# A change to a kernel

A Trainium2 kernel in Tile for eight cores. Each change is traced through the code before it is run; then its result is given, and at the end why.

## The inputs

From the reference program:

~~~python
kernel_name = 'mk_sandwich_d1_jaxref_r8_494994'
~~~

The reference program's inputs, by name, type and shape, before any split over the cores:

~~~text
L0_attn_x: bfloat16 [4, 1024, 128]
L0_attn_w_down_q: bfloat16 [64, 128]
L0_attn_w_down_kv: bfloat16 [64, 128]
L0_attn_w_up_q: bfloat16 [1024, 64]
L0_attn_w_up_k: bfloat16 [1024, 64]
L0_attn_w_up_v: bfloat16 [1024, 64]
L0_attn_w_out: bfloat16 [128, 1024]
L0_attn_ln_scale: bfloat16 [128]
L0_attn_ln_bias: bfloat16 [128]
L0_ffn_router_kernel_DE: bfloat16 [128, 8]
L0_ffn_kernel_gating_EDF: bfloat16 [8, 128, 256]
L0_ffn_kernel_up_EDF: bfloat16 [8, 128, 256]
L0_ffn_kernel_down_EFD: bfloat16 [8, 256, 128]
~~~

## The kernel

This version passes the check below.

~~~python
import numpy as np
from concourse import bass, mybir
dt = mybir.dt
F16, BF, F32 = dt.float16, dt.bfloat16, dt.float32
ACT = mybir.ActivationFunctionType
ALU = mybir.AluOpType
PSUM = bass.MemoryType.PSUM
EPS = 1e-5
NJ = 4
OWN_POS = [0, 1, 6, 7]
PAR_POS = [2, 3, 4, 5]
SEGS = [(256, 256), (0, 128), (128, 128), (512, 256), (768, 256)]
def input_shard_spec():
    return {"L0_attn_x": (("core_a", "core_b"), None, None)}
def _tables():
    inv = 1.0 / 10000.0 ** (np.arange(0, 64, 2, dtype=np.float32) / 64)
    fr = np.outer(np.arange(1024, dtype=np.float32), inv)
    cos = np.concatenate([np.cos(fr), np.cos(fr)], -1)[:, ::2].T
    sin = np.concatenate([np.sin(fr), np.sin(fr)], -1)[:, ::2].T
    C = np.concatenate([cos, cos, cos, cos], 0)
    S = np.concatenate([-sin, sin, -sin, sin], 0)
    tab = np.stack([C, S], 1)
    rope = np.zeros((2, 128, 2, 1024), np.float32)
    for half in range(2):
        for t in range(4):
            own = half * 512 + 4 * np.arange(128) + t
            par = (1 - half) * 512 + 4 * np.arange(128) + t
            rope[half, :, :, OWN_POS[t] * 128 : OWN_POS[t] * 128 + 128] = tab[:, :, own]
            rope[half, :, :, PAR_POS[t] * 128 : PAR_POS[t] * 128 + 128] = tab[:, :, par]
    perm = np.zeros((128, 256), np.float32)
    for h in range(2):
        for i in range(32):
            for two in range(2):
                row = h * 64 + 2 * i + two
                perm[row, h * 64 + two * 32 + i] = 1
                perm[row, 128 + h * 64 + (1 - two) * 32 + i] = 1
    cst = np.concatenate([np.eye(128, dtype=np.float32), perm], 1)
    return rope.astype(np.float16), cst.astype(np.float16)
def kernel(tc, ins, outs):
    nc = tc.nc
    pre = "L0_attn_"
    out = outs[0]
    rope_np, cst_np = _tables()
    rope_d = nc.inline_tensor(rope_np, name="rope_tab")
    cst_d = nc.inline_tensor(cst_np, name="cst_tab")
    x_d = ins[pre + "x"]
    import contextlib
    st = contextlib.ExitStack()
    with st:
        cp = st.enter_context(tc.tile_pool(name="const", bufs=1))
        wp = st.enter_context(tc.tile_pool(name="work", bufs=4))
        pS = st.enter_context(tc.tile_pool(name="pS", bufs=2, space=PSUM))
        pO = st.enter_context(tc.tile_pool(name="pO", bufs=1, space=PSUM))
        pM = st.enter_context(tc.tile_pool(name="pM", bufs=2, space=PSUM))
        pY = st.enter_context(tc.tile_pool(name="pY", bufs=1, space=PSUM))
        snd = [cp.tile([128, 2, 128], F16, name=f"snd{k}") for k in range(2)]
        rcv = [cp.tile([128, 8, 256], F16, name=f"rcv{k}") for k in range(2)]
        mine = cp.tile([128, 4, 128], BF, name="mine")
        PIECES = [(0, 1), (1, 1), (2, 1), (3, 1)]
        STORES = [(0, 1), (1, 1), (2, 2)]
        every_t = [cp.tile([128, 8, n * 128], BF, name=f"every{t}") for t, n in STORES]
        okm = cp.tile([1, 8], F32, name="okm")
        oks = cp.tile([1, 8, 8], F32, name="oks")
        every = [every_t[0][:], every_t[1][:], every_t[2][:, :, 0:128], every_t[2][:, :, 128:256]]
        main = st.enter_context(contextlib.ExitStack())
        cc = main.enter_context(
            tc.collective(
                replica_groups=[list(range(8))],
                shared_outs=[r[:] for r in rcv] + [e[:] for e in every_t] + [oks[:]],
                sems=7,
            )
        )
        main.enter_context(tc.manual_schedule())
        def mm(o, l, r, start=True, stop=True, **kw):
            return nc.tensor.matmul(o, l, r, start=start, stop=stop, **kw)
        def bank(tag="m", dtype=F32):
            if tag == "m":
                return pM.tile([128, 512 if dtype == F32 else 1024], dtype, name="bm", tag="m")
            return {"Y": Y, "pt": Y[:, 256:512].bitcast(F16), "ptb": Y[:, 256:512].bitcast(BF), "ao": Y[:, 128:256], "py": Y[:, 0:128]}[tag]
        Y = pY.tile([128, 512], F32, name="Y")
        held = set()
        def lock(name):
            while name in held:
                yield "hop"
            held.add(name)
        pid = nc.sync.partition_id()
        half = nc.sync.snap(pid & 1)
        ppid = nc.gpsimd.partition_id()
        ph = nc.gpsimd.snap(1 - (ppid & 1))
        pr = nc.s_assert_within(ppid >> 1, 0, 3)
        x_sb = cp.tile([128, 8, 128], BF, name="x_sb")
        cst = cp.tile([128, 384], F16, name="cst")
        rope = cp.tile([128, 2, 1024], F16, name="rope")
        xo = x_d[0, bass.ds(half * 512, 512), :].rearrange("(p t) d -> p t d", t=4)
        xp = x_d[0, bass.ds((1 - half) * 512, 512), :].rearrange("(p t) d -> p t d", t=4)
        nc.sync.dma_start(out=x_sb[:, 0:2, :], in_=xo[:, 0:2, :])
        nc.sync.dma_start(out=x_sb[:, 2:4, :], in_=xp[:, 0:2, :])
        epsh = cp.tile([128, 1], F32, name="epsh")
        nc.vector.memset(epsh[:], float(EPS * EPS / (1.0 + EPS)))
        dummy = cp.tile([128, 1], F32, name="dummy")
        wdn = cp.tile([128, 128], BF, name="wdn")
        nc.scalar.dma_start(out=cst[:], in_=cst_d[:, :])
        nc.scalar.dma_start(out=wdn[0:64, :], in_=ins[pre + "w_down_q"][:, :])
        nc.scalar.dma_start(out=wdn[64:128, :], in_=ins[pre + "w_down_kv"][:, :])
        nc.scalar.activation(dummy[:], epsh[:], ACT.Sqrt)
        sbr = cp.tile([1, 2, 128], BF, name="sbr")
        nc.gpsimd.dma_start(out=sbr[:, 0, :], in_=ins[pre + "ln_scale"][:].unsqueeze(0))
        nc.gpsimd.dma_start(out=sbr[:, 1, :], in_=ins[pre + "ln_bias"][:].unsqueeze(0))
        wqk = cp.tile([128, 4, 128], BF, name="wqk")
        nc.sync.dma_start(out=wqk[:, :, 0:64], in_=ins[pre + "w_up_q"][bass.ds(half * 512, 512), :].rearrange("(t p) c -> p t c", p=128))
        nc.sync.dma_start(out=wqk[:, :, 64:128], in_=ins[pre + "w_up_k"][bass.ds(half * 512, 512), :].rearrange("(t p) c -> p t c", p=128))
        nc.sync.dma_start(out=x_sb[:, 4:6, :], in_=xp[:, 2:4, :])
        nc.sync.dma_start(out=x_sb[:, 6:8, :], in_=xo[:, 2:4, :])
        for a in range(2):
            nc.sync.dma_start(
                out=rope[:, :, 512 * a : 512 * a + 512],
                in_=rope_d[bass.ds(half, 1), :, :, 512 * a : 512 * a + 512].rearrange("o p a b -> p (o a) b"),
            )
        one = cp.tile([1, 1], BF, name="one")
        nc.vector.memset(one[:], 1.0)
        cka = cp.tile([128, 8, 65], F16, name="cka")
        ident = cst[:, 0:128]
        perm = cst[:, 128:384]
        identb = cp.tile([128, 128], BF, name="identb")
        nhalf = cp.tile([128, 4], F32, name="nhalf")
        wv = cp.tile([128, 4, 128], BF, name="wv")
        wT = [cp.tile([128, 4, 256], BF, name=f"wT{s}") for s in range(2)]
        kT = [cp.tile([128, 1024], F16, name=f"kT{j}") for j in range(NJ)]
        qT = [cp.tile([128, 4, 2, 256], F16, name=f"qT{j}") for j in range(NJ)]
        nc.vector.memset(wT[0][64:128], 0.0)
        nc.vector.memset(wT[1][0:64], 0.0)
        nc.gpsimd.memset(nhalf[:], -0.5)
        ones = cp.tile([128, 1], F16, name="ones")
        nc.gpsimd.memset(ones[:], 1.0)
        nc.gpsimd.memset(cka[:, :, 64:65], 1.0)
        def zero(j, e):
            e.memset(qT[j][64:128, :, 0, :], 0.0)
            e.memset(qT[j][0:64, :, 1, :], 0.0)
        zero(0, nc.vector)
        zero(1, nc.gpsimd)
        wdT = cp.tile([128, 128], F16, name="wdT")
        sbf = cp.tile([128, 2], F32, name="sbf")
        bet = cp.tile([128, 1], F32, name="bet")
        wdTu = cp.tile([128, 128], BF, name="wdTu")
        sb2 = cp.tile([128, 2], BF, name="sb2")
        wps = {}
        warm_t = pS.tile([128, 1024], F32, name="S")
        def warm(n):
            for k in range(n):
                mm(warm_t[:, 512 * (k % 2) : 512 * (k % 2) + 384], ident, cst[:])
        def down_weight():
            ps = wps["d"] = bank("m")
            mm(ps[:, 0:128], wdn[:], ident)
            warm(6)
            for k in range(2):
                mm(ps[:, 384 + k : 385 + k], sbr[:, k, :], one[:])
            nc.scalar.copy(wdTu[:], ps[:, 0:128])
            nc.vector.tensor_copy(sbf[:], ps[:, 384:386])
            nc.vector.tensor_scalar(wdT[:], ps[:, 0:128], sbf[:, 0:1], float((1.0 + EPS) ** -0.5), ALU.mult, ALU.mult)
            nc.vector.tensor_copy(sb2[:], ps[:, 384:386])
        def down_bias():
            mm(wps["d"][:, 256:257], wdTu[:], sb2[:, 1:2])
        def up_mm(j2):
            ps = wps[j2] = bank("m")
            for k in range(2):
                mm(ps[:, k * 256 : k * 256 + 256], wqk[:, 2 * j2 + k, :], perm)
        def up_copy(j2, s):
            r = slice(64 * s, 64 * s + 64)
            nc.scalar.copy(wT[s][r, 2 * j2 : 2 * j2 + 2, :].rearrange("p a b -> p (a b)"), wps[j2][r, :])
        bsx = cp.tile([128, 8, 6], F32, name="bsx")
        mvx = cp.tile([128, 8, 2], F32, name="mvx")
        rh = cp.tile([128, 8], F32, name="rh")
        ry = cp.tile([128, 8], F32, name="ry")
        nbx = cp.tile([128, 4], F32, name="nbx")
        xn = cp.tile([128, 8, 128], F16, name="xn")
        xnT = cp.tile([128, 1024], F16, name="xnT")
        cT = cp.tile([128, 1024], F16, name="cT")
        def g_stats(g):
            for i in range(4 * g, 4 * g + 4):
                nc.vector.bn_stats(bsx[:, i, :], x_sb[:, i, :])
            for i in range(4 * g, 4 * g + 4):
                nc.vector.bn_aggr(mvx[:, i, :], bsx[:, i, :])
            s = slice(4 * g, 4 * g + 4)
            if g == 0:
                nc.scalar.activation(rh[:, s], mvx[:, s, 1], ACT.Sqrt, bias=epsh[:, 0:1])
                nc.vector.reciprocal(rh[:, s], rh[:, s])
            else:
                nc.vector.tensor_scalar(rh[:, s], mvx[:, s, 1], epsh[:, 0:1], None, ALU.add)
                nc.gpsimd.tensor_tensor(rh[:, s], rh[:, s], nhalf[:, 0:4], ALU.pow)
        def g_norm(g):
            for i in range(4 * g, 4 * g + 4):
                if g == 1:
                    nc.scalar.activation(xn[:, i, :], x_sb[:, i, :], ACT.Identity, bias=nbx[:, i - 4 : i - 3], scale=rh[:, i : i + 1])
                    continue
                nc.vector.tensor_scalar(xn[:, i, :], x_sb[:, i, :], mvx[:, i, 0:1], rh[:, i : i + 1], ALU.subtract, ALU.mult)
        def g_trans(g):
            pt = bank("pt")
            for i in range(4 * g, 4 * g + 4):
                nc.tensor.transpose(pt[:, (i % 4) * 128 : (i % 4) * 128 + 128], xn[:, i, :], ident)
            if g == 0:
                nc.scalar.copy(xnT[:, 0:512], pt)
            else:
                nc.vector.tensor_copy(xnT[:, 512:1024], pt)
        def g_lat(g):
            sl = slice(512 * g, 512 * g + 512)
            pc = bank("m")
            mm(pc[:], wdT[:], xnT[:, sl])
            if g == 0:
                nc.scalar.activation(cT[:, sl], pc[:], ACT.Identity, bias=bet[:, 0:1])
            else:
                nc.vector.tensor_scalar(cT[:, sl], pc[:], bet[:, 0:1], None, ALU.add)
        def g_cka(g):
            pt = bank("pt")
            for i in range(4):
                c0 = 512 * g + i * 128
                nc.tensor.transpose(pt[:, i * 128 : i * 128 + 128], cT[:, c0 : c0 + 128], ident)
            nc.vector.tensor_copy(cka[:, 4 * g : 4 * g + 4, 0:64], pt[:, 0:512].rearrange("p (t c) -> p t c", t=4)[:, :, 64:128])
        ntag = [0]
        def unit(j, isk, u, eng=None, tags=("m", "m", "Y")):
            isk = int(isk)
            cs = slice(256 * u, 256 * u + 256)
            p = bank(tags[ntag[0] % len(tags)])
            ntag[0] += 1
            for s in range(2):
                mm(p[:, 256 * s : 256 * s + 256], wT[isk][:, j, 128 * s : 128 * s + 128], cT[:, cs])
            t = wp.tile([128, 2, 256], F16, name="rp", bufs=8)
            nc.vector.tensor_mul(t[:], p[:].rearrange("p (s c) -> p s c", s=2), rope[:, :, cs])
            e = eng or nc.gpsimd
            e2 = eng or (nc.vector if len(tags) > 1 else nc.gpsimd)
            if isk:
                e.tensor_add(kT[j][:, cs], t[:, 0, :], t[:, 1, :])
            else:
                for h in range(2):
                    r = slice(64 * h, 64 * h + 64)
                    (e, e2)[h].tensor_add(qT[j][r, u, h, :], t[r, 0, :], t[r, 1, :])
        rl_all = cp.tile([128, 8, 8], F32, name="rl_all")
        blocks = []
        for si, (q0, C) in enumerate(SEGS):
            for j in range(NJ):
                nb = 4 if C == 256 else 2
                for b in range(nb):
                    blocks.append((si, q0, C, j, b, nb))
        Sb, Pb, Ob, Onb = {}, {}, {}, {}
        def QK(i):
            if i >= len(blocks):
                return
            si, q0, C, j, b, nb = blocks[i]
            S = Sb[i] = pS.tile([128, 1024], F32, name="S")
            nk = 512 // C
            u, o = q0 // 256, q0 % 256
            for kk in range(nk):
                kt = b * nk + kk
                mm(S[:, kk * 2 * C : kk * 2 * C + 2 * C], kT[j][:, kt * 128 : kt * 128 + 128], qT[j][:, u, :, o : o + C])
        def EXP(i):
            P = Pb[i] = wp.tile([128, 1024], BF, name="P")
            nc.scalar.activation(P[:], Sb.pop(i)[:], ACT.Exp, scale=0.125)
        def PV(i):
            si, q0, C, j, b, nb = blocks[i]
            nk, nq = 512 // C, C // 128
            P = Pb.pop(i)
            if b == 0:
                Ob[0] = pO.tile([128, 512], F32, name="O")
            Ov = Ob[0][:, 0 : 2 * nq * 66].rearrange("p (h t c) -> p h t c", h=2, t=nq)
            for kk in range(nk):
                kt = b * nk + kk
                for h in range(2):
                    for t in range(nq):
                        mm(
                            Ov[:, h, t, 0:65],
                            P[:, (2 * kk + h) * C + t * 128 : (2 * kk + h) * C + t * 128 + 128],
                            cka[:, kt, :],
                            start=(kt == 0 and h == 0 and t == 0),
                            stop=(kt == 7 and h == 1 and t == nq - 1),
                            skip_group_check=True,
                        )
            if b == nb - 1:
                if j == 0:
                    Onb[si] = wp.tile([128, nq, 512], F16, name="On", bufs=3)
                On = Onb[si]
                t0 = q0 // 128
                rl = rl_all[:, t0 : t0 + nq, 2 * j : 2 * j + 2].rearrange("p t h -> p h t")
                nc.vector.reciprocal(rl, Ov[:, :, :, 64])
                nc.vector.tensor_tensor(
                    On[:, :, j * 128 : j * 128 + 128].rearrange("p t (h c) -> p h t c", h=2),
                    Ov[:, :, :, 0:64],
                    rl.unsqueeze(3).to_broadcast([128, 2, nq, 64]),
                    ALU.mult,
                )
        wo = cp.tile([128, 512], BF, name="wo")
        M = cp.tile([128, 4, 128], F16, name="M")
        wr = cp.tile([128, 8], BF, name="wr")
        wg = cp.tile([128, 8, 256], BF, name="wg")
        wu = cp.tile([128, 8, 256], BF, name="wu")
        wdw = cp.tile([128, 8, 2, 128], BF, name="wdw")
        def late_loads():
            for t in (wo[0:1, 0:1], wr[0:1, 0:1], wg[0:1, 0, 0:1], wu[0:1, 0, 0:1], wdw[0:1, 0, 0, 0:1]):
                nc.vector.tensor_copy(t, cT[0:1, 1023:1024])
            nc.sync.dma_start(out=wo[:], in_=ins[pre + "w_out"][:, bass.ds(half * 512, 512)])
            wv_d = ins[pre + "w_up_v"][bass.ds(half * 512, 512), :].rearrange("(t h p) c -> h p t c", h=2, p=64)
            nc.sync.dma_start(out=wv[0:64, :, 0:64], in_=wv_d[0])
            nc.sync.dma_start(out=wv[64:128, :, 64:128], in_=wv_d[1])
            nc.sync.dma_start(out=wr[:], in_=ins["L0_ffn_router_kernel_DE"][:, :])
            nc.sync.dma_start(out=wg[:], in_=ins["L0_ffn_kernel_gating_EDF"][:, :, :].rearrange("e d f -> d e f"))
            nc.sync.dma_start(out=wu[:], in_=ins["L0_ffn_kernel_up_EDF"][:, :, :].rearrange("e d f -> d e f"))
            nc.sync.dma_start(out=wdw[:], in_=ins["L0_ffn_kernel_down_EFD"][:, :, :].rearrange("e (a p) d -> p e a d", p=128))
        y_sb = cp.tile([128, 4, 128], F32, name="y_sb")
        H = "hop"
        def build_M():
            woT = cp.tile([128, 4, 128], BF, name="woT")
            yield from lock("Y")
            for k in range(4):
                nc.tensor.transpose(bank("ptb")[:, k * 128 : k * 128 + 128], wo[:, k * 128 : k * 128 + 128], identb[:])
            yield H
            nc.vector.tensor_copy(woT[:].rearrange("p a b -> p (a b)"), bank("ptb"))
            yield H
            held.discard("Y")
            ps = bank("m")
            for k in range(4):
                mm(ps[:, k * 128 : k * 128 + 128], wv[:, k, :], woT[:, k, :])
            nc.vector.tensor_copy(M[:].rearrange("p a b -> p (a b)"), ps[:])
        xc = cp.tile([128, 2, 128], F32, name="xc")
        vx2 = cp.tile([128, 2], F32, name="vx2")
        x1m = cp.tile([128, 2, 128], F32, name="x1m")
        def make_xc():
            for t in range(2):
                i = OWN_POS[2 + t]
                nc.gpsimd.tensor_scalar(xc[:, t, :], x_sb[:, i, :], mvx[:, i, 0:1], None, ALU.subtract)
            nc.gpsimd.tensor_scalar(vx2[:], mvx[:, 6:8, 1], 1.0 + EPS, None, ALU.add)
        def make_y(ts):
            for t in ts:
                i = OWN_POS[t]
                nc.gpsimd.tensor_scalar(ry[:, t : t + 1], mvx[:, i, 1:2], EPS, None, ALU.add)
                nc.gpsimd.tensor_tensor(ry[:, t : t + 1], ry[:, t : t + 1], nhalf[:, 0:1], ALU.pow)
                nc.gpsimd.tensor_scalar(y_sb[:, t, :], x_sb[:, i, :], mvx[:, i, 0:1], ry[:, t : t + 1], ALU.subtract, ALU.mult)
        def late_units():
            for j in range(NJ):
                yield from lock("Y")
                unit(j, False, 3, tags=("Y",))
                yield H
                held.discard("Y")
        def out_proj(On, t, mid=None):
            yield from lock("Y")
            pt = bank("pt")
            for j in range(NJ):
                nc.tensor.transpose(pt[:, j * 128 : j * 128 + 128], On[:, t, j * 128 : j * 128 + 128], ident)
            yield H
            OnT = wp.tile([128, 4, 128], F16, name="OnT")
            nc.vector.tensor_copy(OnT[:].rearrange("p a b -> p (a b)"), pt[:])
            if mid:
                mid()
            yield H
            ao_ps = bank("ao")
            for j in range(NJ):
                mm(ao_ps[:, 0:128], OnT[:, j, :], M[:, j, :], start=(j == 0), stop=(j == NJ - 1))
            yield H
        sent = set()
        def send_partial(On, k):
            yield from lock("Y")
            pt = Y[:].bitcast(F16)
            for t in range(2):
                for j in range(NJ):
                    nc.tensor.transpose(pt[:, (4 * t + j) * 128 : (4 * t + j) * 128 + 128], On[:, t, j * 128 : j * 128 + 128], ident)
            yield H
            OnT = wp.tile([128, 8, 128], F16, name="OnT2", bufs=1)
            nc.vector.tensor_copy(OnT[:].rearrange("p a b -> p (a b)"), pt)
            yield H
            yield H
            for t in range(2):
                for j in range(NJ):
                    mm(Y[:, t * 128 : t * 128 + 128], OnT[:, 4 * t + j, :], M[:, j, :], start=(j == 0), stop=(j == NJ - 1))
            yield H
            nc.vector.tensor_copy(snd[k][:].rearrange("p t d -> p (t d)"), Y[:, 0:256])
            held.discard("Y")
            yield H
            sent.add(k)
            inc = cc.remote_dma_broadcast_einops(rcv[k][:], snd[k][:].rearrange("p t d -> p (t d)"), remote_sem=cc.sems[k], repeat="R p f -> S p R f")
            cc.wait_inc(cc.sems[k], inc, acquire=[rcv[k][:]])
        def add_partial(yr, t, n):
            r = rcv[t // 2][:].rearrange("p (a b) f -> p a b f", b=2)
            c = (t % 2) * 128
            rv = r[:, bass.ds(pr, 1), bass.ds(ph, 1), c : c + n * 128]
            y3 = y_sb[:, t : t + n, :].rearrange("p t d -> p (t d)")
            nc.gpsimd.tensor_add(yr[:].rearrange("p t d -> p (t d)").unsqueeze(1).unsqueeze(1), y3.unsqueeze(1).unsqueeze(1), rv)
        def publish(k):
            t, n = PIECES[k]
            sem = cc.sems[2 + k]
            inc = cc.remote_dma_broadcast_einops(every[k], mine[:, t : t + n, :].rearrange("p t d -> p (t d)"), remote_sem=sem, repeat="R p f -> S p R f")
            cc.wait_inc(sem, inc, acquire=[every[k]])
        def store(k):
            t, n = STORES[k]
            ov = out[:, :, :].flatten_outer_dims().rearrange("(r p t) d -> p r t d", r=8, p=128)
            nc.sync.dma_start(out=ov[:, :, t : t + n, :], in_=every_t[k][:].rearrange("p r (t d) -> p r t d", t=n))
        def ln_rstd(src, res, hops=True):
            bs = wp.tile([128, 6], F32, name="bs")
            mv = wp.tile([128, 2], F32, name="mv", bufs=8)
            r = wp.tile([128, 1], F32, name="r", bufs=8)
            nc.vector.bn_stats(bs[:], src)
            yield 200
            nc.vector.bn_aggr(mv[:], bs[:])
            yield 100
            nc.vector.tensor_scalar(r[:], mv[:, 1:2], EPS, None, ALU.add)
            nc.gpsimd.tensor_tensor(r[:], r[:], nhalf[:, 0:1], ALU.pow)
            res[:] = [mv[:, 0:1], r[:]]
            if hops:
                yield H
                yield H
        def tail(On, ti, t):
            yr = wp.tile([128, 1, 128], F32, name="yr")
            yield from out_proj(On, ti, lambda: add_partial(yr, t, 1))
            ao = wp.tile([128, 128], F32, name="ao")
            nc.vector.tensor_add(ao[:], bank("ao"), yr[:, 0, :])
            held.discard("Y")
            yield 200
            yield from tail_rest(ao, t, mine, lambda: publish(t))
        def tail_rest(ao, t, dest, done):
            st_ = []
            yield from ln_rstd(ao[:], st_, False)
            x1 = wp.tile([128, 128], F32, name="x1")
            nc.gpsimd.tensor_scalar(x1[:], ao[:], st_[0], st_[1], ALU.subtract, ALU.mult)
            nc.gpsimd.tensor_add(x1[:], x1[:], x_sb[:, OWN_POS[t], :])
            yield H
            yield H
            yield H
            yield from ln_rstd(x1[:], st_)
            th = wp.tile([128, 128], F16, name="th")
            nc.vector.tensor_scalar(th[:], x1[:], st_[0], st_[1], ALU.subtract, ALU.mult)
            yield H
            yield from lock("Y")
            pt = bank("pt")
            nc.tensor.transpose(pt[:, 0:128], th[:], ident)
            yield H
            tT = wp.tile([128, 128], F16, name="tT")
            nc.vector.tensor_copy(tT[:], pt[:, 0:128])
            yield H
            mm(bank("ao")[:, 0:8], tT[:], wr[:])
            W = wp.tile([128, 8], F32, name="W")
            def router():
                lg = wp.tile([128, 8], F32, name="lg")
                nc.vector.tensor_copy(lg[:], bank("ao")[:, 0:8])
                held.discard("Y")
                yield 70
                srt = wp.tile([128, 8], F32, name="srt")
                nc.vector.max(srt[:], lg[:])
                yield 70
                nm = wp.tile([128, 1], F32, name="nm")
                nc.vector.tensor_scalar(nm[:], srt[:, 0:1], -1.0, None, ALU.mult)
                yield H
                ex = wp.tile([128, 8], F32, name="ex")
                sm = wp.tile([128, 1], F32, name="sm")
                nc.scalar.activation(ex[:], srt[:], ACT.Exp, bias=nm[:, 0:1], accum_out=sm[:, 0:1])
                yield H
                d = wp.tile([128, 1], F32, name="d")
                nc.vector.reciprocal(sm[:], sm[:])
                yield 70
                nc.vector.scalar_tensor_tensor(d[:], ex[:, 1:2], -1.0, sm[:], ALU.add, ALU.mult)
                yield H
                tt = wp.tile([128, 1], F32, name="tt")
                nc.scalar.activation(tt[:], d[:], ACT.Tanh, scale=-0.5)
                yield H
                w2 = wp.tile([128, 2], F32, name="w2")
                W2 = wp.tile([128, 8], F32, name="W2")
                nc.vector.tensor_scalar(w2[:, 0:1], tt[:], -0.25, 0.25, ALU.mult, ALU.add)
                nc.vector.tensor_scalar(w2[:, 1:2], tt[:], 0.5, None, ALU.mult)
                yield 140
                nc.vector.tensor_scalar(W2[:], lg[:], srt[:, 1:2], w2[:, 0:1], ALU.is_ge, ALU.mult)
                nc.vector.tensor_scalar(W[:], lg[:], srt[:, 0:1], w2[:, 1:2], ALU.is_equal, ALU.mult)
                yield 140
                nc.vector.tensor_add(W[:], W[:], W2[:])
                yield H
                state["w"] = True
            state = {}
            bg.append(router())
            yield from lock("experts")
            acc = wp.tile([128, 128], F32, name="acc")
            pgu, tg, hh = {}, {}, {}
            for e in range(9):
                if e < 8:
                    p = pgu[e] = bank("m")
                    for f in range(2):
                        mm(p[:, f * 128 : f * 128 + 128], wg[:, e, f * 128 : f * 128 + 128], tT[:])
                    for f in range(2):
                        mm(p[:, 256 + f * 128 : 384 + f * 128], wu[:, e, f * 128 : f * 128 + 128], tT[:])
                    tg[e] = wp.tile([128, 256], F16, name="tg")
                    nc.scalar.activation(tg[e][:], p[:, 0:256], ACT.Tanh, scale=0.5)
                if e >= 1:
                    p, t_ = pgu.pop(e - 1), tg.pop(e - 1)
                    nc.vector.scalar_tensor_tensor(t_[:], t_[:], 1.0, p[:, 0:256], ALU.add, ALU.mult)
                    yield 330
                    hh[e - 1] = wp.tile([128, 256], F16, name="hh", bufs=9)
                    nc.vector.tensor_mul(hh[e - 1][:], t_[:], p[:, 256:512])
                    yield 330
                yield H
            while not state.get("w"):
                yield H
            pys = []
            acc1 = wp.tile([128, 128], F32, name="acc1")
            for a in range(3):
                if a < 2:
                    pys.append(bank("m"))
                    for n in range(4 * a, 4 * a + 4):
                        for f in range(2):
                            mm(pys[a][:, (n % 4) * 128 : (n % 4) * 128 + 128], hh[n][:, f * 128 : f * 128 + 128], wdw[:, n, f, :], start=(f == 0), stop=(f == 1))
                if a > 0:
                    for n in range(4 * a - 4, 4 * a):
                        py = pys[a - 1][:, (n % 4) * 128 : (n % 4) * 128 + 128]
                        ac = (acc, acc1)[n % 2]
                        if n < 2:
                            nc.vector.tensor_scalar(ac[:], py, W[:, n : n + 1], None, ALU.mult)
                        else:
                            nc.vector.scalar_tensor_tensor(ac[:], py, W[:, n : n + 1], ac[:], ALU.mult, ALU.add)
                        yield 263
                if a == 1:
                    held.discard("experts")
                if a < 2:
                    yield H
            nc.vector.tensor_add(acc[:], acc[:], acc1[:])
            yield H
            yield from ln_rstd(acc[:], st_, False)
            nc.gpsimd.tensor_scalar(acc[:], acc[:], st_[0], st_[1], ALU.subtract, ALU.mult)
            nc.gpsimd.tensor_add(dest[:, t, :], acc[:], x1[:])
            done()
        OnTl = cp.tile([128, 2, 4, 128], F16, name="OnTl")
        yr = cp.tile([128, 2, 128], F32, name="yr2")
        def early_last(On):
            while 1 not in sent:
                yield H
            add_partial(yr, 2, 2)
            yield from lock("Y")
            pt = Y[:].bitcast(F16)
            for t in range(2):
                for j in range(NJ - 1):
                    nc.tensor.transpose(pt[:, t * 512 + j * 128 : t * 512 + j * 128 + 128], On[:, t, j * 128 : j * 128 + 128], ident)
            yield H
            nc.vector.tensor_copy(OnTl[:, :, 0:3, :].rearrange("p t a b -> p t (a b)"), pt.rearrange("p (t c) -> p t c", t=2)[:, :, 0:384])
            held.discard("Y")
        def last_tail(On):
            V = nc.vector
            while early in bg:
                run_bg(1000)
            nc.scalar.activation(dummy[:], epsh[:], ACT.Silu)
            pt = bank("m", F16)
            for t in range(2):
                nc.tensor.transpose(pt[:, t * 128 : t * 128 + 128], On[:, t, 384:512], ident)
            V.tensor_copy(OnTl[:, :, 3, :], pt[:, 0:256].rearrange("p (t c) -> p t c", t=2))
            for t in range(2):
                for j in range(NJ):
                    mm(Y[:, t * 128 : t * 128 + 128], OnTl[:, t, j, :], M[:, j, :], start=(j == 0), stop=(j == NJ - 1))
            run_bg(1000)
            ao = cp.tile([128, 2, 128], F32, name="ao2")
            V.tensor_add(ao[:].rearrange("p t d -> p (t d)"), Y[:, 0:256], yr[:].rearrange("p t d -> p (t d)"))
            def ln2(src, name):
                bs = cp.tile([128, 2, 6], F32, name=name + "b")
                mv = cp.tile([128, 2, 2], F32, name=name + "m")
                r = cp.tile([128, 2], F32, name=name + "r")
                for t in range(2):
                    V.bn_stats(bs[:, t, :], src[:, t, :])
                for t in range(2):
                    V.bn_aggr(mv[:, t, :], bs[:, t, :])
                V.tensor_scalar(r[:], mv[:, :, 1], EPS, None, ALU.add)
                nc.gpsimd.tensor_tensor(r[:], r[:], nhalf[:, 0:2], ALU.pow)
                return mv, r
            def norm2(dst, src, mr):
                mv, r = mr
                for t in range(2):
                    V.tensor_scalar(dst[:, t, :], src[:, t, :], mv[:, t, 0:1], r[:, t : t + 1], ALU.subtract, ALU.mult)
            warm = pS.tile([128, 1024], F32, name="S")
            for k in range(18):
                mm(warm[:, (k % 2) * 512 : (k % 2) * 512 + 512], ident, xnT[:, 0:512])
            x1 = cp.tile([128, 2, 128], F32, name="x12")
            cj = cp.tile([128, 2, 128], F32, name="cj")
            cov = cp.tile([128, 2], F32, name="cov")
            mv1, r1 = ln2(ao, "l1")
            run_bg(1000)
            for t in range(2):
                V.tensor_tensor_reduce(cj[:, t, :], ao[:, t, :], xc[:, t, :], 2.0 / 128.0, 0.0, ALU.mult, ALU.add, cov[:, t : t + 1])
            v2 = cp.tile([128, 2], F32, name="v2")
            r2 = cp.tile([128, 2], F32, name="r2")
            V.scalar_tensor_tensor(v2[:], r1[:], -EPS, cov[:], ALU.mult, ALU.add)
            for t in range(2):
                V.scalar_tensor_tensor(v2[:, t : t + 1], v2[:, t : t + 1], r1[:, t : t + 1], vx2[:, t : t + 1], ALU.mult, ALU.add)
            nc.gpsimd.tensor_tensor(r2[:], v2[:], nhalf[:, 0:2], ALU.pow)
            norm2(x1, ao, (mv1, r1))
            V.tensor_add(x1[:], x1[:], xc[:])
            th = cp.tile([128, 2, 128], F16, name="th2")
            for t in range(2):
                V.tensor_scalar(th[:, t, :], x1[:, t, :], r2[:, t : t + 1], None, ALU.mult)
            guard_rows()
            run_bg(1000)
            pt = bank("pt")
            for t in range(2):
                nc.tensor.transpose(pt[:, t * 128 : t * 128 + 128], th[:, t, :], ident)
            tT = cp.tile([128, 256], F16, name="tT2")
            V.tensor_copy(tT[:], pt[:, 0:256])
            while bg:
                run_bg(1000)
            pl = Y[:, 0:16]
            for t in range(2):
                mm(pl[:, 8 * t : 8 * t + 8], tT[:, t * 128 : t * 128 + 128], wr[:])
            sg, pu = {}, {}
            def gates(k):
                pg = pS.tile([128, 1024], F32, name="S")
                for e in (2 * k, 2 * k + 1):
                    for f in range(2):
                        c = (e % 2) * 512 + f * 256
                        mm(pg[:, c : c + 256], wg[:, e, f * 128 : f * 128 + 128], tT[:])
                sg[k] = wp.tile([128, 1024], F16, name="sg")
                for h in range(2):
                    nc.scalar.activation(sg[k][:, 512 * h : 512 * h + 512], pg[:, 512 * h : 512 * h + 512], ACT.Silu)
            def ups(e):
                p = pu[e] = bank("m")
                for f in range(2):
                    mm(p[:, f * 256 : f * 256 + 256], wu[:, e, f * 128 : f * 128 + 128], tT[:])
            lg = cp.tile([128, 2, 8], F32, name="lg2")
            srt = cp.tile([128, 2, 8], F32, name="srt2")
            ex = cp.tile([128, 2, 8], F32, name="ex2")
            dn = cp.tile([128, 2, 8], F32, name="dn2")
            sm = cp.tile([128, 2], F32, name="sm2")
            d = cp.tile([128, 2], F32, name="d2")
            tt = cp.tile([128, 2], F32, name="tt2")
            w2 = cp.tile([128, 2, 2], F32, name="w22")
            W = cp.tile([128, 2, 8], F32, name="W2")
            W2 = cp.tile([128, 2, 8], F32, name="W22")
            hh, py = {}, {}
            def mul(e):
                hh[e] = wp.tile([128, 512], F16, name="hh2", bufs=8)
                V.tensor_mul(hh[e][:], sg[e // 2][:, (e % 2) * 512 : (e % 2) * 512 + 512], pu[e][:])
            def down(e):
                if e % 2 == 0:
                    py["b"] = pO.tile([128, 512], F32, name="O") if e % 4 == 0 else Y
                p = py[e] = py["b"][:, (e % 2) * 256 : (e % 2) * 256 + 256]
                for t in range(2):
                    for f in range(2):
                        mm(p[:, t * 128 : t * 128 + 128], hh[e][:, f * 256 + t * 128 : f * 256 + t * 128 + 128], wdw[:, e, f, :], start=(f == 0), stop=(f == 1))
            acc = cp.tile([128, 2, 128], F32, name="acc2")
            accp = cp.tile([128, 2, 128], F32, name="accp")
            bs3 = cp.tile([128, 2, 6], F32, name="bs3")
            mv3 = cp.tile([128, 2, 2], F32, name="mv3")
            r3 = cp.tile([128, 2], F32, name="r3")
            def add(e, t):
                p = py[e][:, t * 128 : t * 128 + 128]
                if e == 0:
                    V.tensor_scalar(acc[:, t, :], p, W[:, t, 0:1], None, ALU.mult)
                else:
                    V.scalar_tensor_tensor(acc[:, t, :], p, W[:, t, e : e + 1], acc[:, t, :], ALU.mult, ALU.add)
            def aw(e):
                w = accp if e == 1 else wp.tile([128, 2, 128], F32, name="aw")
                for t in range(2):
                    nc.scalar.mul(w[:, t, :], py[e][:, t * 128 : t * 128 + 128], W[:, t, e : e + 1])
                if e != 1:
                    for t in range(2):
                        nc.gpsimd.tensor_add(accp[:, t, :], accp[:, t, :], w[:, t, :])
            for t in range(2):
                nc.gpsimd.tensor_scalar(x1m[:, t, :], x1[:, t, :], mvx[:, OWN_POS[2 + t], 0:1], None, ALU.add)
            gates(0)
            V.tensor_copy(lg[:].rearrange("p t e -> p (t e)"), pl)
            for t in range(2):
                V.max(srt[:, t, :], lg[:, t, :])
            V.tensor_tensor(ex[:], srt[:], srt[:, :, 0:1].to_broadcast([128, 2, 8]), ALU.subtract)
            nc.scalar.activation(ex[:], ex[:], ACT.Tanh, scale=0.5)
            ups(0)
            guard_count(pO.tile([128, 512], F32, name="O"))
            ups(1)
            gates(1)
            mul(0)
            V.tensor_scalar(dn[:], ex[:], -1.0, 1.0, ALU.mult, ALU.add)
            ups(2)
            mul(1)
            V.reciprocal(dn[:], dn[:])
            ups(3)
            gates(2)
            mul(2)
            V.scalar_tensor_tensor(ex[:], ex[:], 1.0, dn[:], ALU.add, ALU.mult)
            ups(4)
            mul(3)
            V.reduce_sum(sm[:], ex[:], axis=mybir.AxisListType.X)
            ups(5)
            V.reciprocal(sm[:], sm[:])
            down(0)
            V.scalar_tensor_tensor(d[:], ex[:, :, 1], -1.0, sm[:], ALU.add, ALU.mult)
            nc.scalar.activation(tt[:], d[:], ACT.Tanh, scale=-0.5)
            gates(3)
            V.tensor_tensor(W2[:], lg[:], srt[:, :, 1:2].to_broadcast([128, 2, 8]), ALU.is_ge)
            V.tensor_tensor(W[:], lg[:], srt[:, :, 0:1].to_broadcast([128, 2, 8]), ALU.is_equal)
            mul(4)
            down(1)
            ups(6)
            V.tensor_scalar(w2[:, :, 0], tt[:], -0.5, 0.5, ALU.mult, ALU.add)
            V.tensor_tensor(W[:], W[:], tt[:].unsqueeze(2).to_broadcast([128, 2, 8]), ALU.mult)
            V.tensor_tensor(W2[:], W2[:], w2[:, :, 0:1].to_broadcast([128, 2, 8]), ALU.mult)
            mul(5)
            V.tensor_add(W[:], W[:], W2[:])
            down(2)
            down(3)
            ups(7)
            aw(1)
            add(0, 0)
            mul(6)
            add(0, 1)
            down(4)
            mul(7)
            down(5)
            guard_send()
            aw(3)
            add(2, 0)
            add(2, 1)
            down(6)
            aw(5)
            down(7)
            for e in (4, 6, 7):
                for t in range(2):
                    add(e, t)
            for t in range(2):
                V.tensor_add(acc[:, t, :], acc[:, t, :], accp[:, t, :])
            for t in range(2):
                V.bn_stats(bs3[:, t, :], acc[:, t, :])
            for t in range(2):
                V.bn_aggr(mv3[:, t, :], bs3[:, t, :])
            for t in range(2):
                V.tensor_scalar(r3[:, t : t + 1], mv3[:, t, 1:2], EPS, None, ALU.add)
                nc.gpsimd.tensor_tensor(r3[:, t : t + 1], r3[:, t : t + 1], nhalf[:, 0:1], ALU.pow)
            for t in range(2):
                V.tensor_scalar(acc[:, t, :], acc[:, t, :], mv3[:, t, 0:1], r3[:, t : t + 1], ALU.subtract, ALU.mult)
                V.tensor_add(mine[:, 2 + t, :], acc[:, t, :], x1m[:, t, :])
                publish(2 + t)
        RANGE = (1e-30, 1e30)
        okt = cp.tile([128, 64], F32, name="okt")
        okf = cp.tile([128, 64], F16, name="okf")
        bad = cp.tile([1, 1], F32, name="bad")
        badi = cp.tile([1, 1], dt.int32, name="badi")
        def guard_rows():
            rl = rl_all[:].rearrange("p a b -> p (a b)")
            nc.vector.tensor_scalar(okt[:], rl, RANGE[0], RANGE[1], ALU.max, ALU.min)
            nc.vector.tensor_tensor(okf[:], okt[:], rl, ALU.is_equal)
        def guard_count(ps):
            mm(ps[0:1, 0:64], ones[:], okf[:])
            nc.vector.reduce_sum(okm[:], ps[0:1, 0:64].rearrange("p (a b) -> p a b", a=8), axis=mybir.AxisListType.X)
        def guard_send():
            sem = cc.sems[6]
            inc = cc.remote_dma_broadcast_einops(oks[:], okm[:], remote_sem=sem, repeat="R p f -> S p R f")
            cc.wait_inc(sem, inc, acquire=[oks[:]])
        def guard_flag():
            nc.vector.reduce_sum(bad[:], oks[:].rearrange("p a b -> p (a b)"), axis=mybir.AxisListType.X)
            nc.vector.tensor_scalar(badi[:], bad[:], 65535.5, None, ALU.is_lt)
        def fallback():
            V = nc.vector
            fin = cp.tile([128, 4, 128], BF, name="fin")
            allf = cp.tile([128, 8, 512], BF, name="allf")
            aos = [cp.tile([128, 128], F32, name=f"ao_f{t}") for t in range(4)]
            for t in range(4):
                nc.gpsimd.tensor_copy(aos[t][:], y_sb[:, t, :])
            with tc.For_i(0, 2, 1) as hh:
                if True:
                    r = bass.ds(hh * 512, 512)
                    nc.sync.dma_start(out=wqk[:, :, 0:64], in_=ins[pre + "w_up_q"][r, :].rearrange("(t p) c -> p t c", p=128))
                    nc.sync.dma_start(out=wqk[:, :, 64:128], in_=ins[pre + "w_up_k"][r, :].rearrange("(t p) c -> p t c", p=128))
                    nc.sync.dma_start(out=wo[:], in_=ins[pre + "w_out"][:, r])
                    wv_d = ins[pre + "w_up_v"][r, :].rearrange("(t h p) c -> h p t c", h=2, p=64)
                    nc.sync.dma_start(out=wv[0:64, :, 0:64], in_=wv_d[0])
                    nc.sync.dma_start(out=wv[64:128, :, 64:128], in_=wv_d[1])
                    for j2 in range(2):
                        up_mm(j2)
                        up_copy(j2, 0)
                        up_copy(j2, 1)
                    for _ in build_M():
                        pass
                    for j in range(NJ):
                        for u in range(4):
                            unit(j, True, u, V, tags=("m",))
                        for u in (0, 3):
                            unit(j, False, u, V, tags=("m",))
                    for t in range(4):
                        c0 = OWN_POS[t] * 128
                        u, o = c0 // 256, c0 % 256
                        On = wp.tile([128, 512], F16, name="Onf", bufs=2)
                        for j in range(NJ):
                            for h in range(2):
                                S = pS.tile([128, 1024], F32, name="S")
                                for c in range(2):
                                    mm(S[:, c * 512 : c * 512 + 512], qT[j][:, u, h, o : o + 128], kT[j][:, c * 512 : c * 512 + 512])
                                mx = wp.tile([128, 1], F32, name="mx")
                                V.reduce_max(mx[:], S[:], axis=mybir.AxisListType.X)
                                V.tensor_scalar(mx[:], mx[:], -0.125, None, ALU.mult)
                                P = wp.tile([128, 1024], BF, name="P")
                                l = wp.tile([128, 1], F32, name="lf")
                                nc.scalar.activation(P[:], S[:], ACT.Exp, bias=mx[:, 0:1], scale=0.125, accum_out=l[:, 0:1])
                                pt = bank("m", BF)
                                for kt in range(8):
                                    nc.tensor.transpose(pt[:, kt * 128 : kt * 128 + 128], P[:, kt * 128 : kt * 128 + 128], identb[:])
                                PT = wp.tile([128, 1024], BF, name="PTf", bufs=2)
                                V.tensor_copy(PT[:], pt[:])
                                O = pO.tile([128, 512], F32, name="O")
                                for kt in range(8):
                                    mm(O[:, 0:64], PT[:, kt * 128 : kt * 128 + 128], cka[:, kt, 0:64], start=(kt == 0), stop=(kt == 7))
                                V.reciprocal(l[:], l[:])
                                V.tensor_scalar(On[:, j * 128 + h * 64 : j * 128 + h * 64 + 64], O[:, 0:64], l[:, 0:1], None, ALU.mult)
                        for _ in out_proj(On[:].unsqueeze(1), 0):
                            pass
                        V.tensor_add(aos[t][:], bank("ao"), aos[t][:])
                        held.discard("Y")
                for t in range(4):
                    bg.append(tail_rest(aos[t], t, fin, lambda: None))
                    while bg:
                        run_bg(1000)
            with tc.collective(replica_groups=[list(range(8))], shared_outs=[allf[:]], sems=1) as c2:
                inc = c2.remote_dma_broadcast_einops(allf[:], fin[:].rearrange("p t d -> p (t d)"), remote_sem=c2.sems[0], repeat="R p f -> S p R f")
                c2.wait_inc(c2.sems[0], inc, acquire=[allf[:]])
            ov = out[:, :, :].flatten_outer_dims().rearrange("(r p t) d -> p r (t d)", r=8, p=128)
            nc.gpsimd.dma_start(out=ov, in_=allf[:])
        bg = []
        def run_bg(budget):
            live = list(bg)
            while live and budget > 0:
                for g in list(live):
                    try:
                        c = next(g)
                    except StopIteration:
                        bg.remove(g)
                        live.remove(g)
                        continue
                    if c == H:
                        live.remove(g)
                    else:
                        budget -= c
        g_stats(0)
        g_norm(0)
        down_weight()
        nc.scalar.activation(dummy[:], epsh[:], ACT.Exp)
        g_trans(0)
        up_mm(0)
        up_copy(0, 0)
        down_bias()
        warm(2)
        nc.vector.tensor_copy(bet[:], wps["d"][:, 256:257])
        g_lat(0)
        warm(5)
        up_copy(0, 1)
        g_stats(1)
        zero(2, nc.gpsimd)
        zero(3, nc.gpsimd)
        nc.gpsimd.memset(wv[:], 0.0)
        nc.gpsimd.tensor_copy(identb[:], ident)
        unit(0, False, 1, nc.vector, tags=("Y",))
        unit(0, True, 0, nc.vector, tags=("m",))
        nc.vector.scalar_tensor_tensor(nbx[:], mvx[:, 4:8, 0], -1.0, rh[:, 4:8], ALU.mult, ALU.mult)
        unit(0, True, 1, nc.vector, tags=("m",))
        g_norm(1)
        warm(6)
        QK(0)
        EXP(0)
        g_trans(1)
        QK(1)
        g_lat(1)
        EXP(1)
        unit(0, True, 2, nc.vector, tags=("m",))
        up_mm(1)
        up_copy(1, 0)
        unit(0, True, 3, nc.vector, tags=("m",))
        up_copy(1, 1)
        nblk = len(blocks)
        first_unit = {0: 1, 1: 0, 3: 2, 4: 3}
        LOOK = 5
        todo = []
        for i, (si, q0, C, j, b, nb) in enumerate(blocks):
            if b == 0 and si in first_unit and i > 0:
                todo.append((i, j, False, first_unit[si]))
            if si == 0 and i > 3:
                todo.append((i, j, True, b))
        def next_unit(*tags):
            _, j, isk, u = todo.pop(0)
            unit(j, isk, u, tags=tags)
        QK(2)
        EXP(2)
        QK(3)
        g_cka(0)
        next_unit("m", "m")
        next_unit("m", "m")
        EXP(3)
        PV(0)
        g_cka(1)
        next_unit("m", "m")
        PV(1)
        QK(4)
        late_loads()
        next_unit("m", "m")
        PV(2)
        for i in range(4, nblk + 1):
            if i < nblk:
                EXP(i)
                QK(i + 1)
            closes = blocks[i - 1][4] == blocks[i - 1][5] - 1
            if closes and i < 32:
                PV(i - 1)
            n = 0
            while todo and (todo[0][0] <= i + LOOK and n < 2 or i > 9 and n < 1 and (i < 19 or i % 2 == 0)):
                next_unit(*(("m", "m", "Y") if i < 13 else ("m",)))
                n += 1
            if i in (20, 21, 22, 23):
                make_y([i - 20])
            if i == 36:
                make_xc()
            if i == 12:
                bg.append(build_M())
            run_bg(1000)
            if not closes or i >= 32:
                PV(i - 1)
            si, q0, C, j, b, nb = blocks[i - 1]
            if j == NJ - 1 and closes:
                On = Onb[si]
                if si in (0, 3):
                    bg.insert(0, send_partial(On, si // 3))
                elif si in (1, 2):
                    bg.append(tail(On, 0, si - 1))
            if i == nblk - 3:
                early = early_last(Onb[4])
                bg.insert(0, early)
        last_tail(Onb[4])
        while bg:
            run_bg(1000)
        for k in range(3):
            store(k)
        guard_flag()
        any_bad = nc.values_load(badi[0:1, 0:1])
        main.close()
        with tc.If(any_bad, preferred_fallthrough_block=False):
            fallback()
~~~

## The check

Each version is built for the chip and then run in the instruction-level simulator with its race detector on. The run must end, and the outputs must be finite and agree with the reference within bounds. A version can fail by a data race, a semaphore race, a deadlock, NaN or inf, wrong values, a read of memory that it has not written, or a refusal by the build. The simulator fills memory that was never written with NaN and refuses most reads of bytes that still belong to an earlier tile. Tile gives a tile its slot at its first write; tiles of one tag take their slots in the order in which the code first writes them, while other ready work may be reordered; a deadlock over slots is found when the kernel is built.

## Change 1, to the kernel above

~~~diff
--- before.py
+++ after.py
@@ -9,6 +9,7 @@
 NJ = 4
 OWN_POS = [0, 1, 6, 7]
 PAR_POS = [2, 3, 4, 5]
+MAKE_Y = {19: 0, 29: 1, 40: 2, 44: 3}
 SEGS = [(256, 256), (0, 128), (128, 128), (512, 256), (768, 256)]
 def input_shard_spec():
     return {"L0_attn_x": (("core_a", "core_b"), None, None)}
@@ -83,6 +84,8 @@
             while name in held:
                 yield "hop"
             held.add(name)
+        wz = cp.tile([128, 512], F16, name="wz")
+        nc.vector.memset(wz[:], 0.0)
         pid = nc.sync.partition_id()
         half = nc.sync.snap(pid & 1)
         ppid = nc.gpsimd.partition_id()
@@ -147,11 +150,11 @@
         warm_t = pS.tile([128, 1024], F32, name="S")
         def warm(n):
             for k in range(n):
-                mm(warm_t[:, 512 * (k % 2) : 512 * (k % 2) + 384], ident, cst[:])
+                mm(warm_t[:, 512 * (k % 2) : 512 * (k % 2) + 512], wz[:, 0:128], wz[:])
         def down_weight():
             ps = wps["d"] = bank("m")
             mm(ps[:, 0:128], wdn[:], ident)
-            warm(6)
+            warm(4)
             for k in range(2):
                 mm(ps[:, 384 + k : 385 + k], sbr[:, k, :], one[:])
             nc.scalar.copy(wdTu[:], ps[:, 0:128])
@@ -252,7 +255,7 @@
                 kt = b * nk + kk
                 mm(S[:, kk * 2 * C : kk * 2 * C + 2 * C], kT[j][:, kt * 128 : kt * 128 + 128], qT[j][:, u, :, o : o + C])
         def EXP(i):
-            P = Pb[i] = wp.tile([128, 1024], BF, name="P")
+            P = Pb[i] = wp.tile([128, 1024], BF, name="P", bufs=6)
             nc.scalar.activation(P[:], Sb.pop(i)[:], ACT.Exp, scale=0.125)
         def PV(i):
             si, q0, C, j, b, nb = blocks[i]
@@ -780,7 +783,7 @@
                                 mx = wp.tile([128, 1], F32, name="mx")
                                 V.reduce_max(mx[:], S[:], axis=mybir.AxisListType.X)
                                 V.tensor_scalar(mx[:], mx[:], -0.125, None, ALU.mult)
-                                P = wp.tile([128, 1024], BF, name="P")
+                                P = wp.tile([128, 1024], BF, name="P", bufs=6)
                                 l = wp.tile([128, 1], F32, name="lf")
                                 nc.scalar.activation(P[:], S[:], ACT.Exp, bias=mx[:, 0:1], scale=0.125, accum_out=l[:, 0:1])
                                 pt = bank("m", BF)
@@ -821,6 +824,7 @@
                         live.remove(g)
                     else:
                         budget -= c
+        warm(7)
         g_stats(0)
         g_norm(0)
         down_weight()
@@ -829,10 +833,10 @@
         up_mm(0)
         up_copy(0, 0)
         down_bias()
-        warm(2)
+        warm(1)
         nc.vector.tensor_copy(bet[:], wps["d"][:, 256:257])
         g_lat(0)
-        warm(5)
+        warm(3)
         up_copy(0, 1)
         g_stats(1)
         zero(2, nc.gpsimd)
@@ -840,22 +844,22 @@
         nc.gpsimd.memset(wv[:], 0.0)
         nc.gpsimd.tensor_copy(identb[:], ident)
         unit(0, False, 1, nc.vector, tags=("Y",))
+        nc.vector.scalar_tensor_tensor(nbx[:], mvx[:, 4:8, 0], -1.0, rh[:, 4:8], ALU.mult, ALU.mult)
         unit(0, True, 0, nc.vector, tags=("m",))
-        nc.vector.scalar_tensor_tensor(nbx[:], mvx[:, 4:8, 0], -1.0, rh[:, 4:8], ALU.mult, ALU.mult)
         unit(0, True, 1, nc.vector, tags=("m",))
         g_norm(1)
-        warm(6)
+        warm(4)
         QK(0)
         EXP(0)
         g_trans(1)
         QK(1)
         g_lat(1)
         EXP(1)
-        unit(0, True, 2, nc.vector, tags=("m",))
         up_mm(1)
         up_copy(1, 0)
-        unit(0, True, 3, nc.vector, tags=("m",))
         up_copy(1, 1)
+        unit(0, True, 2, nc.vector, tags=("m",))
+        unit(0, True, 3, nc.vector, tags=("Y",))
         nblk = len(blocks)
         first_unit = {0: 1, 1: 0, 3: 2, 4: 3}
         LOOK = 5
@@ -865,28 +869,35 @@
                 todo.append((i, j, False, first_unit[si]))
             if si == 0 and i > 3:
                 todo.append((i, j, True, b))
-        def next_unit(*tags):
+        def next_unit(*tags, eng=None):
             _, j, isk, u = todo.pop(0)
-            unit(j, isk, u, tags=tags)
+            unit(j, isk, u, eng, tags=tags)
         QK(2)
         EXP(2)
+        next_unit("m", "m")
+        next_unit("m", eng=nc.vector)
+        g_cka(0)
         QK(3)
-        g_cka(0)
-        next_unit("m", "m")
-        next_unit("m", "m")
         EXP(3)
+        QK(4)
         PV(0)
+        next_unit("m")
         g_cka(1)
-        next_unit("m", "m")
+        EXP(4)
+        next_unit("m")
+        QK(5)
         PV(1)
-        QK(4)
-        late_loads()
-        next_unit("m", "m")
         PV(2)
-        for i in range(4, nblk + 1):
+        EXP(5)
+        QK(6)
+        PV(3)
+        PV(4)
+        for i in range(6, nblk + 1):
             if i < nblk:
                 EXP(i)
                 QK(i + 1)
+            if i == 7:
+                late_loads()
             closes = blocks[i - 1][4] == blocks[i - 1][5] - 1
             if closes and i < 32:
                 PV(i - 1)
@@ -894,8 +905,8 @@
             while todo and (todo[0][0] <= i + LOOK and n < 2 or i > 9 and n < 1 and (i < 19 or i % 2 == 0)):
                 next_unit(*(("m", "m", "Y") if i < 13 else ("m",)))
                 n += 1
-            if i in (20, 21, 22, 23):
-                make_y([i - 20])
+            if i in MAKE_Y:
+                make_y([MAKE_Y[i]])
             if i == 36:
                 make_xc()
             if i == 12:
~~~

### Trace

1. Hunks in diff order.
 - `MAKE_Y` table: moves the four `make_y` calls to i = 19, 29, 40 and 44.
 - New `wz` [128, 512] F16 in `cp`, zeroed on `nc.vector`.
 - `warm` now multiplies `wz` by `wz` into 512 columns of `warm_t`; its repeat counts change, and a `warm(7)` runs first.
 - Tag `P` gets `bufs=6` in `EXP` and in `fallback`.
 - `nbx` is computed one unit earlier.
 - `up_mm(1)` and its copies move ahead of `unit(0, True, 2)`; `unit(0, True, 3)` now uses Y.
 - `next_unit` gains `eng`.
 - The prologue before the block loop is reordered and the loop starts at 6. `late_loads()` moves to i = 7.

2. `wz` and `warm`. `nc.vector.memset(wz[:], 0.0)` precedes every `warm` in program order. The operands are a 128-column stationary and a 512-column moving F16 tile in SBUF. The output `512 * (k % 2)` to +512 is exactly one 2 KiB bank of `warm_t`. The PSUM page caps a matmul output at one bank of 512 fp32, which this meets. Nothing reads `warm_t`. Closed.

3. SBUF growth: `wz` adds 1024 bytes and `P` adds 2 × 2048 bytes, so 5 KiB. The large constants (qT 16 KiB, kT 8, rcv 8, every 8, expert weights 12, allf 8 and the rest) come to about 106 KiB. The work tags (P 12, rp 8, sg 8, hh2 8, On 6, hh 4.5 and others) come to about 76 KiB. The Trainium skill's SBUF page gives about 208 KiB usable. The total, near 182 KiB plus small tiles, is not within 5 KiB of that. Both `P` calls carry the same `bufs=6`. Closed.

4. `nbx` reads `mvx[:, 4:8, 0]` and `rh[:, 4:8]`. Both are written in `g_stats(1)`, which still precedes it. `g_norm(1)` still follows it. Closed by `g_stats(1)`.

5. Could the `m` slots (two) or the S slots (two) lock? `up_mm(1)` takes an `m` bank; both `up_copy(1, ...)` calls read it before `unit(0, True, 2)` takes the next. `unit(0, True, 3)` writes Y, whose previous reader is the `g_trans(1)` copy to `xnT`. For S the order is warm_t, S0, S1, S2, S3, S4, S5, S6. S4 waits for EXP(2), S5 for EXP(3), S6 for EXP(4), and each of these is issued before the matching QK. No cycle appears. For P, P0 to P5 fill six slots and P6 waits only for PV(0). Closed.

6. `next_unit("m", eng=nc.vector)` calls `unit(j, isk, u, eng, tags=tags)`; the signature is `unit(j, isk, u, eng=None, tags=...)`. With `eng` given, both adds run on the vector engine on SBUF data. Legal.

7. `todo`, by hand. Segment 0 has C = 256, nb = 4, so blocks 0 to 15 have j = i // 4 and b = i % 4. At i = 4, `first_unit[0]` is 1, so (4, 1, False, 1) is appended, then (4, 1, True, 0). Then come (5, 1, True, 1), (6, 1, True, 2), (7, 1, True, 3), (8, 2, False, 1) and so on. The initial units cover j = 0 fully: q unit 1 and k units 0 to 3.

8. New prologue. After `EXP(2)` two units run: (4, 1, False, 1) and (4, 1, True, 0). Then come `g_cka(0)`, `QK(3)`, `EXP(3)`, `QK(4)`. `QK(4)` reads `qT[1]` u = 1 and `kT[1]` tiles 0 and 1, columns 0 to 255; both are written. `PV(0)` reads cka tiles 0 and 1, written by `g_cka(0)`. Next is unit (5, 1, True, 1), then `g_cka(1)`, `EXP(4)`, unit (6, 1, True, 2). `QK(5)` reads columns 256 to 511: written. `PV(1)`, `PV(2)`, `EXP(5)` follow; `QK(6)` reads columns 512 to 767: written. `PV(3)` and `PV(4)` follow. Four units have been popped, as before the change.

9. First loop trip, i = 6: `EXP(6)` and then `QK(i + 1)`, that is `QK(7)`. Block 7 is j = 1, b = 3; `nk = 512 // C` = 2, so kt = 6 and 7. It reads `kT[1][:, 768:1024]`. Who writes those bytes before this? Only `unit(1, True, 3)` does, through `e.tensor_add(kT[j][:, cs], ...)` with cs = 768 to 1024. That unit is the head of `todo`, popped by the `while todo` loop lower in this same trip, after `QK(7)`.

10. Does anything else fill them? `zero(j, e)` writes only `qT`. `kT` is a `bufs=1` constant tile with no memset. Before the change, the loop's trips at i = 4 and 5 popped (7, 1, True, 3) with `todo[0][0] <= i + LOOK`, ahead of `QK(7)` at i = 6. The change deleted those two trips but kept only four prologue pops. The later write is seen as a write after that read, so dependency tracking cannot bring it forward. The read is of never-written bytes.

11. Consequence: the simulator holds NaN there, so S7 and P7 would carry NaN into head pair 1 of segment 0. `guard_rows` might send this to `fallback`, but the read itself is already a failure.

12. Later trips. At i = 6 the two pops are (7, 1, True, 3) and (8, 2, False, 1); at i = 7 they are (8, 2, True, 0) and (9, 2, True, 1). The second pair comes after that trip's `QK(8)`, which needs `kT[2]` columns 0 to 255 from (8, 2, True, 0). So `QK(8)` reads unwritten bytes as well, and the shortage is not confined to one block.

13. `late_loads` at i = 7 precedes `build_M` at i = 12, and `wv` is zeroed earlier. `make_y` for t = 0 at 19 precedes the tail added at i = 24; t = 1 at 29 precedes i = 32; t = 2 and 3 at 40 and 44 precede `early_last` at 61. Closed.

14. Weighing: no slot cycle or space fault was found that the build would meet first. The certain fault on every schedule is `QK(7)` reading `kT[1][:, 768:1024]` before its only writer. The forecast is a read of never-written memory; its visible sign could also be reported as NaN.

Verdict before the run: it reads memory that it has not written, or goes out of bounds (chance of passing: 3 in 100).

### Result

The version read memory that it had not written, or went out of bounds.

~~~text
concourse.bass_interp.WorkerFailure: Worker process crashed during simulation: 1 (exit code 1), 2 (exit code 1), 3 (exit code 1), 4 (exit code 1), 5 (exit code 1), 6 (exit code 1), 7 (exit code 1), 8 (exit code 1)
Worker 1 raised RuntimeError: Attempt to read data for sbuf tensor kT1_173 (id: 33) accessed memory that's uninitialized
(The other workers' errors are in this exception's `raised`, and on stderr.)
~~~

## Trying a fix

Steps 9, 10 and 12 found it: `kT1_173` is `kT[1]`, read by `QK(7)` before the unit (7, 1, True, 3). One more prologue pop must supply that unit; the trip at i = 6 then pops both block 8 units ahead of `QK(8)`, so one line mends both.

~~~diff
--- before.py
+++ after.py
@@ -891,4 +891,5 @@
         EXP(5)
         QK(6)
+        next_unit("m")
         PV(3)
         PV(4)
~~~

The added pop writes `kT[1][:, 768:1024]` before the loop. The trips at i = 6 to 10 then pop (8, 8), (9, 10), (11, 12), (12, 13) and (14, 15), each before the QK that needs it. The extra unit takes one `m` bank and one of eight `rp` slots, both freed by work already issued. No SBUF is added. The remaining risk is a fault in the reordered prologue that the crash hid; none shows. Chance of passing: 90 in 100.

The patched version passed the check.

The run confirms that one more pop before the loop clears both early reads, of `kT[1]` and of `kT[2]`; the patched version was not run on a chip. It cures the fault. It gives up no part of the change, though no run tested the other hunks alone. By the same count, the line would also serve after `PV(4)`, still ahead of the loop (not run).

## Why change 1 failed

The check's text gives the rule: a version can fail by a read of memory that it has not written. Dependencies follow program order, so a later write cannot move ahead of the read. Before the change, the loop trip at i = 4 popped the missing unit two trips ahead of its reader. A chip would be harmed too: it would multiply whatever bytes lie there, and `guard_rows` only catches reciprocals of row sums outside `RANGE`, so finite stale bytes could pass it (not run).

The trace in hindsight. Steps 7 to 9 decided it, with step 10's search for another writer. Two statements are false. Step 10: "trips at i = 4 and 5 popped (7, 1, True, 3)". The trip at i = 4 alone popped it, with (8, 2, False, 1); i = 5 took (8, 2, True, 0) and (9, 2, True, 1). Step 6: "both adds run on the vector engine". That fits only a q unit: the call with `eng=nc.vector` pops (4, 1, True, 0), a k unit, which makes one add.

The second fault, in step 12, is real in the failing code by the same count, though the run stopped before it could show. The patched version stays one pop ahead until the trip at i = 11, where the failing version's order catches up. The result settles step 14's doubt: the report is the uninitialized read itself, not NaN.

To carry over. When a software-pipelined loop starts at a later trip, count the queue pops that the dropped trips made, and check for each lookahead read such as `QK(i + 1)` that its producer is popped earlier in program order.
